# A change to a kernel

A Trainium2 kernel in raw Bass. Each change is traced through the code before it is run; then its result is given, and at the end why.

## The inputs

From the reference program:

~~~python
kernel_name = 'mk_decoder_postln_d1_seqx_r4_f9fe51'
~~~

The reference program's inputs, by name, type and shape:

~~~text
x: float32 [32, 100, 256]
ctx_1024: float32 [32, 361, 256]
mask_1xSxS2_ik1: int32 [1, 100, 361]
L0_attn_W_q: float32 [256, 256]
L0_attn_W_k: float32 [256, 256]
L0_attn_W_v: float32 [256, 256]
L0_attn_W_o: float32 [256, 256]
L0_attn_W_down_kv: float32 [256, 64]
L0_attn_W_up_k: float32 [64, 256]
L0_attn_W_up_v: float32 [64, 256]
L0_xattn_Wq: float32 [64, 256]
L0_xattn_bq: float32 [64]
L0_xattn_Wk: float32 [64, 256]
L0_xattn_bk: float32 [64]
L0_xattn_Wv: float32 [64, 256]
L0_xattn_bv: float32 [64]
L0_xattn_Wo: float32 [256, 64]
L0_xattn_bo: float32 [256]
L0_ffn_Wg: float32 [256, 16]
L0_ffn_bg: float32 [16]
L0_ffn_W1: float32 [16, 256, 1024]
L0_ffn_b1: float32 [16, 1024]
L0_ffn_W2: float32 [16, 1024, 256]
L0_ffn_b2: float32 [16, 256]
~~~

## The kernel

This version passes the check below. Parts that the changes do not touch are left out, as marked.

~~~python
from contextlib import ExitStack
import numpy as np
import concourse.bass as bass
from concourse import mybir
F32 = mybir.dt.float32
F32R = mybir.dt.float32r
I32 = mybir.dt.int32
U32 = mybir.dt.uint32
ALU = mybir.AluOpType
ACT = mybir.ActivationFunctionType
AX_X = mybir.AxisListType.X
P = 128
B, S, D = 32, 100, 256
DC = D // P
H, HD = 16, 16
HQ = 4
HP = P // HD
Q = H // HQ
STRIP = P // HQ
DL = 64
M = 361
MT = [(0, 128), (128, 128), (256, 105)]
DK = 64
E, HID = 16, 1024
HC = HID // P
T = B * S
CAP = -(-T // E)
HALF = CAP // 2
ROW = 260
GATE, TOK = D, D + 1
FAR = 1.0e6
MASKED = -1.0e30
EPS = 1e-5
LOOP0, LOOP1 = 4, 14
STEPS = 20
C_ID, C_DEC, C_TRI, C_HM, C_REV, C_TOK = 0, 128, 228, 328, 336, 368
C_ALL = 400
def constants():
    c = np.zeros((P, C_ALL), np.float32)
    i = np.arange(S)
    c[:, C_ID:C_ID + P] = np.eye(P)
    t = i.astype(np.float32)
    c[:S, C_DEC:C_DEC + S] = np.exp(np.float32(-0.01) * np.abs(t[:, None] - t[None, :])) / np.float32(16.0)
    c[:S, C_TRI:C_TRI + S] = i[:, None] <= i[None, :]
    c[:, C_HM:C_HM + HP] = np.arange(P)[:, None] // HD == np.arange(HP)[None, :]
    c[:, C_REV:C_REV + 2 * E] = np.tile(E - np.arange(E), 2)[None, :]
    c[:S, C_TOK:C_TOK + B] = i[:, None] + S * np.arange(B)[None, :]
    return c
def decoder_kernel(nc, a, out):
    ctx = ExitStack()
    with ctx:
        def sb(name, shape, dt=F32):
            return ctx.enter_context(nc.sbuf_tensor(name, shape, dt))
        def sem(name):
            return ctx.enter_context(nc.semaphore(name))
        bank = [ctx.enter_context(nc.psum_tensor(f"bank{i}", [P, 512], F32)) for i in range(8)]
        psS, psT, psO, M0, M1, M2 = bank[0:2], bank[2:4], bank[4], bank[5], bank[6], bank[7]
        psH, psX, psY = bank[0:4], bank[4], bank[5:7]
        cst = sb("cst", [P, C_ALL])
        ident = cst[:, C_ID:C_ID + P]
        dec = cst[0:S, C_DEC:C_DEC + S]
        tri = cst[0:S, C_TRI:C_TRI + S]
        hm = cst[:, C_HM:C_HM + HP]
        rev = cst[0:S, C_REV:C_REV + 2 * E].rearrange("p (s e) -> p s e", s=2)
        tok = cst[0:S, C_TOK:C_TOK + B]
        ones = sb("ones", [P, P])
# ... lines 67 to 87 left out
        xN = sb("xN", [S, 2, D])
        qh, ql = sb("qh", [P, DC, 2 * S], F32R), sb("ql", [P, DC, 2 * S], F32R)
        latT = sb("latT", [DL, 2 * S])
        kh, kl = sb("kh", [P, DC, S], F32R), sb("kl", [P, DC, S], F32R)
        kMh, kMl = sb("kMh", [P, 2, DC, HP, S], F32R), sb("kMl", [P, 2, DC, HP, S], F32R)
        vS = sb("vS", [S, 2, H, STRIP])
        onesS = sb("onesS", [S, 2, STRIP])
        space = sb("space", [P, H * S])
# ... lines 96 to 124 left out
        x3 = sb("x3", [S, 2, D])
# ... lines 126 to 155 left out
        slots = nc.dram_tensor("slots", [E * CAP, ROW], F32, kind="Internal").ap()
# ... lines 157 to 163 left out
        s_wc, s_q, s_lat, s_k, s_v, s_S, s_PT, s_PV, s_wo = map(
            sem, "s_wc s_q s_lat s_k s_v s_S s_PT s_PV s_wo".split())
        s_x1T, s_qh, s_kv, s_vh, s_B, s_BT, s_o, s_wo2, s_x2T, s_lg, s_cum = map(
            sem, "s_x1T s_qh s_kv s_vh s_B s_BT s_o s_wo2 s_x2T s_lg s_cum".split())
        s_bT, s_h, s_y = map(sem, "s_bT s_h s_y".split())
        e_q, e_v, e_exp, e_PT, e_x1T, e_qh, e_kv, e_vh, e_BT, e_B, e_o, e_x2T, e_le, e_row, e_x1, e_x2, e_x3 = map(
            sem, "e_q e_v e_exp e_PT e_x1T e_qh e_kv e_vh e_BT e_B e_o e_x2T e_le e_row e_x1 e_x2 e_x3".split())
        e_bT, e_h, e_hh, e_w2 = map(sem, "e_bT e_h e_hh e_w2".split())
        d_msk, d_wc, d_lat, d_k, d_max, d_rec, d_aT, d_z1, d_st1, d_mv1 = map(
            sem, "d_msk d_wc d_lat d_k d_max d_rec d_aT d_z1 d_st1 d_mv1".split())
        d_B, d_nm, d_rv, d_z2, d_st2, d_mv2, d_lg, d_st3, d_mv3 = map(
            sem, "d_B d_nm d_rv d_z2 d_st2 d_mv2 d_lg d_st3 d_mv3".split())
        d_lmax, d_ld, d_key, d_kmax, d_oh, d_pose, d_pos, d_base, d_slot, d_seen, d_den, d_row = map(
            sem, "d_lmax d_ld d_key d_kmax d_oh d_pose d_pos d_base d_slot d_seen d_den d_row".split())
        d_hl, d_w2 = sem("d_hl"), sem("d_w2")
        e_k, d_kl, d_ql, p_k = map(sem, "e_k d_kl d_ql p_k".split())
        d_h, d_yb, d_zf, d_stf, d_mvf, d_tok = map(sem, "d_h d_yb d_zf d_stf d_mvf d_tok".split())
        p_sub, p_row0, p_set, p_ve1, p_rs1, p_sh1, p_ve2, p_rs2, p_sh2, p_ve3, p_rs3, p_sh3 = map(
            sem, "p_sub p_row0 p_set p_ve1 p_rs1 p_sh1 p_ve2 p_rs2 p_sh2 p_ve3 p_rs3 p_sh3".split())
        p_vef, p_rsf, p_yo = map(sem, "p_vef p_rsf p_yo".split())
        o_empty = sem("o_empty")
        o_x3 = [sem(f"o_x3{i}") for i in range(2)]
# ... lines 186 to 188 left out
            def __init__(self, u, s):
                self.u, self.s = u, s
                self.peeled = isinstance(u, int)
            def live(self, k):
                return not self.peeled or 0 <= 2 * self.u + self.s - k < B
            def at(self, per, k, j):
                return self.u * (2 * per) + (per * (self.s - k) + j)
            def half_at(self, k):
                return self.u * 16 + (((self.s - k) // 2) + 1) * 16
            def par(self, k):
                return (self.s - k) % 2
            def pair_live(self, k):
                return not self.peeled or 0 <= self.u - k < B // 2
            def pair(self, k, per=1, j=1):
                return self.u * per + (j - k * per)
            def batch(self, k):
                return self.u * 2 + (self.s - k)
        def experts(eng, expert):
            for r in range(2):
                expert(0, r, r == 1, False, False)
            with eng.Fori(1, E // 2 - 1) as v:
                for r in range(2):
                    expert(v, r, True, True, False)
            for r in range(2):
                expert(E // 2 - 1, r, True, True, r == 1)
        def turns(eng, step):
            for u in range(LOOP0):
                for s in range(2):
                    step(Step(u, s))
            with eng.Fori(LOOP0, LOOP1) as u:
                for s in range(2):
                    step(Step(u, s))
            for u in range(LOOP1, STEPS):
                for s in range(2):
                    step(Step(u, s))
        N_W = 3
        N_LATE = 13
        N_SET = 11
        def waits(eng, *pairs):
            values = [v if isinstance(v, int) else eng.to_reg(v) for _, v in pairs]
            eng.wait_ge(l_w, 16 * N_W)
            for (s_, _), v in zip(pairs, values):
                eng.wait_ge(s_, v)
        block = ctx.enter_context(nc.Block())
        @block.sync
        def _(sp):
# ... lines 235 to 237 left out
            def load_xT(t0):
                sp.dma_start(xT[:, :, :], xT_v[:, :, bass.ds(t0, 2 * S)]).then_inc(l_xT, 16)
            def load_xN(b, i):
                sp.dma_start(xN[:, i, :], a["x"][bass.ds(b, 1), :, :].rearrange("o s d -> (o s) d")).then_inc(l_xN[i], 16)
            def load_cT(b, i):
                sp.dma_start(cT[:, i, :, :], ctx_v[:, :, bass.ds(b, 1), :].rearrange("p c o m -> p c (o m)")).then_inc(l_cT[i], 16)
            def load_w1(e, r):
                sp.dma_start(w1[:, r, :, :], a["w1"][bass.ds(e, 1), :, :].rearrange("o (c p) h -> p (o c) h", p=P)).then_inc(l_w1[r], 16)
            def load_w2(e, r):
                sp.dma_start(w2[:, r, :, :], a["w2"][bass.ds(e, 1), :, :].rearrange("o (c p) h -> p (o c) h", p=P)).then_inc(l_w2[r], 16)
            def load_b1(e, r):
                sp.dma_start(b1[:, r, :], a["b1"][bass.ds(e, 1), :, :].rearrange("o p j -> p (o j)")).then_inc(l_w1[r], 16)
            def load_b2(e, r):
                sp.dma_start(b2[:, r, :], a["b2"][bass.ds(e, 1), :].broadcast_to([HALF, D])).then_inc(l_bz[r], 16)
            def load_bx(e, r):
                sp.dma_start(bx[:, r, :, :], slots[bass.ds(e * CAP, CAP), :].rearrange("(i p) c -> p i c", p=HALF)).then_inc(l_bx[r], 16)
            def load_bz(e, r):
                sp.dma_start(bz[:, r, :, :], slots[bass.ds(e * CAP, CAP), :].rearrange("(i p) c -> p i c", p=HALF)).then_inc(l_bz[r], 16)
            n, sem_w = [0], [l_w]
            def w(dst, src):
                sp.dma_start(dst, src).then_inc(sem_w[0], 16)
                n[0] += 1
# ... lines 260 to 292 left out
                load_w2(r, r)
                load_b2(r, r)
            assert n[0] == N_W + N_LATE, n[0]
            def step(st):
                s = st.s
                if s == 1 and st.pair_live(-2):
                    sp.wait_ge(s_q, st.pair(-1))
                    load_xT(st.batch(-3) * S)
                if st.live(2) and st.live(0):
                    sp.wait_ge(d_z1, st.at(1, 2, 1))
                    load_xN(st.batch(0), s)
                if st.live(3) and st.live(1):
                    sp.wait_ge(s_kv, st.at(1, 3, 1))
                    load_cT(st.batch(1), st.par(1))
                if st.live(7):
                    sp.wait_ge(e_x3, st.at(1, 7, 1))
                    sp.dma_start(out_v[bass.ds(st.batch(7) * S, S), :], x3[:, st.par(7), :]).then_inc(o_x3[st.par(7)], 16)
            turns(sp, step)
            for i in range(2):
                sp.wait_ge(o_row[i], 16 * (B // 2))
            for r in range(2):
                load_bx(r, r)
                load_bz(r, r)
            def residual_rows(v, r):
                waits(sp, (d_zf, v * 4 + 2 * r), (d_tok, v * 2 + r))
                load_b2(v * 2 + (r + 1), 1 - r)
                load_bz(v * 2 + (r + 1), 1 - r)
# ... lines 320 to 341 left out
        def _(pe):
            mm = pe.matmul
            def wait_latest(*users):
                for there, s_, value in users:
                    if there:
                        pe.wait_ge(s_, value)
                        return
# ... lines 349 to 357 left out
            def project_latent(p):
                pe.wait_ge(l_xT, p * 16)
                for c in range(DC):
                    i = mm(M1[0:DL, 0:2 * S], wc[:, c, :], xT[:, c, :], start=c == 0, stop=c == DC - 1)
                i.then_inc(s_lat, 1)
            def project_q():
                for o in range(DC):
                    for c in range(DC):
                        i = mm(M2[:, o * 2 * S:(o + 1) * 2 * S], wq[:, c, o * P:(o + 1) * P], xT[:, c, :],
                               start=c == 0, stop=c == DC - 1)
                i.then_inc(s_q, 1)
            def project_k(half_):
                for o in range(DC):
                    i = mm(M0[:, o * S:(o + 1) * S], wuk[:, o * P:(o + 1) * P], latT[:, half_ * S:(half_ + 1) * S],
                           start=True, stop=True)
                i.then_inc(s_k, 1)
            def context_values(st, *bank_free):
                waits(pe, *bank_free)
                for m, (m0, mn) in enumerate(MT):
                    i = pe.transpose(M1[0:mn, m * DK:(m + 1) * DK], kvT[DK:2 * DK, m0:m0 + mn],
                                     ident[DK:2 * DK, DK:2 * DK])
                i.then_inc(s_vh, 1)
# ... lines 380 to 385 left out
            def project_v(half_, bank_):
                mm(bank_[0:S, 0:D], latT[:, half_ * S:(half_ + 1) * S], wuv[:, :], start=True, stop=True).then_inc(s_v, 1)
            def project_cross(st, k):
                pe.wait_ge(e_o, st.at(1, k, 1))
                mm(M1[0:S, 0:D], oT[:, :], xwo[:, :], start=True, stop=True).then_inc(s_wo2, 1)
            def cross_scores(st):
                pe.wait_ge(e_qh, st.at(1, 4, 1))
                if st.live(0):
                    pe.wait_ge(d_kl, st.at(1, 0, 1))
                mm(M0[0:S, 0:M], qhT[:, :], kvT[0:DK, :], start=True, stop=True).then_inc(s_B, 1)
            def slot0(st):
                s = st.s
                if st.live(3):
                    pe.wait_ge(l_cT[st.par(3)], st.half_at(3))
                    wait_latest((st.live(5), d_z2, st.at(1, 5, 1)),
                                (s == 0 and st.live(4), e_vh, st.at(1, 4, 1)), (s == 0 and st.pair_live(0), d_lat, st.pair(0)),
                                (st.live(1), e_v, st.at(1, 1, 1)))
                    for c in range(DC):
                        i = mm(M1[:, 0:M], xwkv[:, c, :], cT[:, st.par(3), c, :], start=c == 0, stop=c == DC - 1)
                    i.then_inc(s_kv, 1)
            def slot1(st):
# ... lines 407 to 421 left out
                if st.live(3):
                    pe.wait_ge(e_x1, st.at(1, 3, 1))
                    pe.wait_ge(e_kv, st.at(1, 3, 1))
                    for c in range(DC):
                        i = pe.transpose(M1[:, c * S:(c + 1) * S], x1[:, st.par(3), c * P:(c + 1) * P], ident[0:S, 0:S])
                    i.then_inc(s_x1T, 1)
            def slot2(st):
                s = st.s
                if s == 1 and st.pair_live(-1):
                    wait_latest((st.live(3), e_x1T, st.at(1, 3, 1)), (st.live(1), e_v, st.at(1, 1, 1)))
                    project_latent(st.pair(-1))
                if st.live(3):
                    if s == 0:
                        context_values(st, (e_x1T, st.at(1, 3, 1)))
                    else:
                        pe.wait_ge(e_x1T, st.at(1, 3, 1))
                    wait_latest((st.live(2), d_z1, st.at(1, 2, 1)), (True, d_B, st.at(1, 4, 1)))
                    for c in range(DC):
                        i = mm(M0[0:DK, 0:S], xwq[:, c, :], x1T[:, c, :], start=c == 0, stop=c == DC - 1)
                    i.then_inc(s_qh, 1)
                if s == 0 and st.pair_live(4):
                    pe.wait_ge(d_oh, st.pair(4))
                    wait_latest((st.live(6), e_x2T, st.at(1, 6, 1)), (st.pair_live(0), d_ql, st.pair(0)), (st.live(5), e_BT, st.at(1, 5, 1)),
                                (st.live(7), d_lg, st.at(1, 7, 1)), (st.pair_live(5), d_pose, st.pair(5)))
                    places = M2[0:S, E:3 * E]
                    mm(places, tri, oh[:, :, :], start=True, stop=False)
                    mm(places, ones[0:S, 0:S],
                       seen[:, :].rearrange("p (o e) -> p o e", o=1).broadcast_to([S, 2, E]), start=False, stop=False)
                    mm(M2[0:S, 2 * E:3 * E], ones[0:S, 0:S], oh[:, 0, :], start=False, stop=True).then_inc(s_cum, 1)
                if st.live(6):
                    pe.wait_ge(e_x2T, st.at(1, 6, 1))
                    for c in range(DC):
                        i = mm(M2[0:S, 0:E], x2T[:, c, :], wg[:, c, :], start=c == 0, stop=c == DC - 1)
                    i.then_inc(s_lg, 1)
            def slot3_early(st):
                s = st.s
                if st.live(-1):
                    if s == 1:
                        pe.wait_ge(d_lat, st.pair(-1))
                    wait_latest((st.live(3), e_qh, st.at(1, 3, 1)), (st.live(2), d_z1, st.at(1, 2, 1)),
                                (True, d_kl, st.at(1, 0, 1)))
                    project_k(1 - s)
                if s == 1 and st.live(3):
                    context_values(st, (d_lat, st.pair(-1)) if st.pair_live(-1) else (e_x1T, st.at(1, 3, 1)))
                if s == 0 and st.live(0):
                    wait_latest((st.live(3), e_vh, st.at(1, 3, 1)), (True, d_lat, st.pair(0)))
                    project_v(0, M1)
            def slot3(st):
                s = st.s
                if st.live(4):
                    pe.wait_ge(e_B, st.at(1, 4, 1))
                    wait_latest((s == 0 and st.pair_live(4), d_pose, st.pair(4)), (st.live(6), d_lg, st.at(1, 6, 1)),
                                (s == 1 and st.live(0), e_v, st.at(1, 0, 1)), (s == 0 and st.pair_live(0), d_ql, st.pair(0)),
                                (st.live(5), e_BT, st.at(1, 5, 1)))
                    for m, (m0, mn) in enumerate(MT):
                        i = pe.transpose(M2[0:mn, m * S:(m + 1) * S], pB[:, m0:m0 + mn], ident[0:S, 0:S])
                    i.then_inc(s_BT, 1)
# ... lines 479 to 499 left out
            def step(st):
                s = st.s
                for g, others in enumerate((slot0, slot1, slot2, slot3)):
                    if st.live(1):
                        pe.wait_ge(e_exp, st.at(Q, 1, g + 1))
                        if g >= 2 or st.live(2):
                            pe.wait_ge(e_PT, st.at(Q, 1, g - 1))
                        for j in range(HQ):
                            i = pe.transpose(psT[g % 2][0:S, j * S:(j + 1) * S], pr[:, g * HQ + j, :], ident[0:S, 0:S])
                        i.then_inc(s_PT, 1)
                    if g == 0 and s == 0 and st.live(4):
                        cross_scores(st)
                    if g == 0 and s == 1 and st.live(5):
                        project_cross(st, 5)
                    if g == 3:
                        slot3_early(st)
                    if st.live(0):
                        if g == 0:
                            if s == 0:
                                pe.wait_ge(d_ql, st.pair(0))
                            pe.wait_ge(d_k, st.at(1, 0, 1))
                        if g % 2 == 0:
                            pe.wait_ge(p_k, st.at(2, 0, 1 + g // 2))
                        if g >= 2 or st.live(1):
                            pe.wait_ge(d_max, st.at(Q, 0, g - 1))
                        c, h0 = g // 2, HQ * (g % 2)
                        for q_, k_, first, end in ((qh, kMh, True, False), (ql, kMh, False, False), (qh, kMl, False, True)):
                            i = mm(psS[g % 2][0:S, 0:HQ * S], q_[:, c, s * S:(s + 1) * S], k_[:, s, c, h0:h0 + HQ, :],
                                   start=first, stop=end)
                        i.then_inc(s_S, 1)
                    if g == 0 and s == 1 and st.live(4):
                        cross_scores(st)
                    others(st)
                    if st.live(1):
                        pe.wait_ge(e_PT, st.at(Q, 1, g + 1))
                        if g == 0:
                            pe.wait_ge(e_v, st.at(1, 1, 1))
                            if st.live(2):
                                pe.wait_ge(d_aT, st.at(1, 2, 1))
                        for k in range(2):
                            for j in range(HQ):
                                rows = slice(j * STRIP, (j + 1) * STRIP)
                                cols = slice((k * DC + g // 2) * S, (k * DC + g // 2 + 1) * S)
                                of = vS[:, st.par(1), g * HQ + j, :] if k == 0 else onesS[:, g % 2, :]
                                i = mm(psO[rows, cols], of, pT[:, g % 2, j, :], start=g == k == 0, stop=g == Q - 1 and k == 1,
                                       tile_position=(0, j * STRIP))
                        i.then_inc(s_PV, 1)
                ends(st)
# ... lines 548 to 550 left out
            def rows_in(r, loaded):
                pe.wait_ge(l_bx[r], loaded)
                for c in range(DC):
                    for i in range(2):
                        k = c * 2 + i
                        ins = pe.transpose(psX[:, k * HALF:(k + 1) * HALF], bx[:, r, i, c * P:(c + 1) * P], ident[0:HALF, 0:HALF])
                ins.then_inc(s_bT, 1)
# ... lines 558 to 593 left out
        def _(act):
            def copy(dst, src):
                return act.activation(dst, src, ACT.Copy)
            def put_q(p):
                act.wait_ge(s_q, p)
                copy(qh[:, :, :].rearrange("p c t -> p (c t)"), M2[:, 0:DC * 2 * S]).then_inc(e_q, 1)
            def put_k(n):
                act.wait_ge(s_k, n)
                if not isinstance(n, int) or n > 1:
                    act.wait_ge(d_k, n - 1)
                copy(kh[:, :, :].rearrange("p c t -> p (c t)"), M0[:, 0:DC * S]).then_inc(e_k, 1)
            def put_v(st, k, bank_):
                act.wait_ge(s_v, st.at(1, k, 1))
                for o in range(2):
                    i = copy(vS[:, st.par(k), :, :].rearrange("p (c o j) w -> p c o j w", c=DC, o=2)[:, :, o, :, o * HD:(o + 1) * HD],
                             bank_[0:S, 0:D].rearrange("p (c o j d) -> p c o j d", c=DC, o=2, j=HQ)[:, :, o, :, :])
                i.then_inc(e_v, 1)
            def normalise(dst, z, rs, s_sh, s_x, value, *free):
                waits(act, (s_sh, value), *free)
                act.activation(dst, z, ACT.Identity, bias=rs[:, 1:2], scale=rs[:, 0:1]).then_inc(s_x, 1)
            def put_context_values(st):
                act.wait_ge(s_vh, st.at(1, 3, 1))
                copy(vh[:, st.par(3), 0:2, 0:DK], M1[:, 0:2 * DK].rearrange("p (m d) -> p m d", m=2))
                copy(vh[0:MT[2][1], st.par(3), 2, 0:DK], M1[0:MT[2][1], 2 * DK:3 * DK]).then_inc(e_vh, 1)
            def probabilities(st, k, g):
                act.wait_ge(p_sub, st.at(Q, k, g + 1))
                if st.live(k + 1):
                    act.wait_ge(s_PT, st.at(Q, k + 1, g + 1))
                act.activation(pr[:, g * HQ:(g + 1) * HQ, :], sc[:, g * HQ:(g + 1) * HQ, :], ACT.Exp).then_inc(e_exp, 1)
            put_q(1)
            put_k(1)
            def step(st):
                s = st.s
                for g in range(Q):
# ... lines 628 to 645 left out
                    if g == 1:
# ... lines 647 to 658 left out
                        if st.live(7):
                            if st.live(9):
                                act.wait_ge(o_row[st.par(7)], st.half_at(9))
                            copy(row[:, st.par(7), 0:D], x2[:, st.par(7), :]).then_inc(e_row, 1)
                    if g == 2:
                        if st.live(3):
                            if s == 0:
                                put_context_values(st)
                            act.wait_ge(s_qh, st.at(1, 3, 1))
                            act.activation(qhT[:, :], M0[0:DK, 0:S], ACT.Identity, bias=xbq[:, :]).then_inc(e_qh, 1)
                    if g == 3:
                        if st.live(-1):
                            put_k(st.at(1, -1, 1))
                        if s == 1 and st.live(3):
                            put_context_values(st)
                        if s == 0 and st.live(0):
                            put_v(st, 0, M1)
                        if st.live(4):
# ... lines 677 to 697 left out
            def rows_in(n, r):
                act.wait_ge(s_bT, n)
                copy(bxT[:, r, :, :].rearrange("p c t -> p (c t)"), psX[:, 0:DC * CAP]).then_inc(e_bT, 1)
# ... lines 701 to 723 left out
        def _(dve):
            def normal_stats(z, stats, moments, s_z, n_z, s_st, s_mv, value):
                dve.wait_ge(s_z, n_z)
                dve.bn_stats(stats, z).then_inc(s_st, 1)
                waits(dve, (s_st, value))
                dve.bn_aggr(moments, stats).then_inc(s_mv, 1)
            dve.wait_ge(s_wc, 1)
            dve.tensor_copy(wc[:, :, :].rearrange("p c l -> p (c l)"), M0[:, 0:DC * DL]).then_inc(d_wc, 1)
            def put_latent(p):
                dve.wait_ge(s_lat, p)
                dve.tensor_copy(latT[:, :], M1[0:DL, 0:2 * S]).then_inc(d_lat, 1)
            def put_low_queries(p):
                dve.wait_ge(e_q, p)
                dve.tensor_tensor(ql[:, :, :].rearrange("p c t -> p (c t)"), M2[:, 0:DC * 2 * S],
                                  qh[:, :, :].rearrange("p c t -> p (c t)").bitcast(F32), ALU.subtract).then_inc(d_ql, 1)
            def put_keys(n, i):
                dve.wait_ge(e_k, n)
                if not isinstance(n, int) or n > 1:
                    dve.wait_ge(p_k, n * 2 - 2)
                dve.tensor_tensor(kl[:, :, :].rearrange("p c t -> p (c t)"), M0[:, 0:DC * S],
                                  kh[:, :, :].rearrange("p c t -> p (c t)").bitcast(F32), ALU.subtract).then_inc(d_kl, 1)
                dve.tensor_tensor(kMh[:, i, :, :, :],
                                  kh[:, :, :].bitcast(F32).rearrange("p c (o t) -> p c o t", o=1).broadcast_to([P, DC, HP, S]),
                                  hm.rearrange("p (o h q) -> p o h q", o=1, q=1).broadcast_to([P, DC, HP, S]),
                                  ALU.mult).then_inc(d_k, 1)
            def masked_scores(st):
                waits(dve, (s_B, st.at(1, 4, 1)), *[(e_B, st.at(1, 5, 1))] * st.live(5))
                dve.tensor_tensor_reduce(sB[:, :], M0[0:S, 0:M], msk[:, :], 1.0, -3.0e38, ALU.add, ALU.max,
                                         mxB[:, :]).then_inc(d_B, 1)
                dve.wait_ge(d_B, st.at(1, 4, 1))
                dve.tensor_scalar(nmB[:, :], mxB[:, :], -0.125, None, ALU.mult).then_inc(d_nm, 1)
            def second_residual(st, k):
                dve.wait_ge(e_B, st.at(1, k, 1))
                dve.reciprocal(rvB[:, :], rsB[:, st.par(k):st.par(k) + 1]).then_inc(d_rv, 1)
                dve.wait_ge(d_rv, st.at(1, k, 1))
                dve.wait_ge(s_wo2, st.at(1, k, 1))
                if st.live(k + 1):
                    dve.wait_ge(e_x2, st.at(1, k + 1, 1))
                dve.scalar_tensor_tensor(out=z2[:, :], in0=M1[0:S, 0:D], scalar=rvB[:, :], in1=x1[:, st.par(k), :],
                                         op0=ALU.mult, op1=ALU.add).then_inc(d_z2, 1)
            def second_stats(st, k):
                normal_stats(z2[:, :], st2[:, :], mv2[:, :], d_z2, st.at(1, k, 1), d_st2, d_mv2, st.at(1, k, 1))
            put_latent(1)
            dve.wait_ge(l_w, 16 * N_W)
            put_low_queries(1)
            put_keys(1, 0)
            dve.wait_ge(l_late, 16 * N_LATE)
            dve.tensor_scalar(msk[:, :], mski[:, :], 0.0, MASKED, ALU.is_equal, ALU.mult).then_inc(d_msk, 1)
            def step(st):
                s = st.s
                if s == 0 and st.live(4):
                    masked_scores(st)
                for g in range(Q):
                    if st.live(0):
                        waits(dve, (s_S, st.at(Q, 0, g + 1)), *[(e_exp, st.at(Q, 1, g + 1))] * st.live(1))
                        for j in range(HQ):
                            h = g * HQ + j
# ... lines 781 to 785 left out
                    if g == 1 and st.live(2):
                        dve.wait_ge(s_wo, st.at(1, 2, 1))
                        dve.wait_ge(l_xN[st.par(2)], st.half_at(2))
                        if st.live(3):
                            dve.wait_ge(e_x1, st.at(1, 3, 1))
                        dve.tensor_tensor(z1[:, :], M0[0:S, 0:D], xN[:, st.par(2), :], ALU.add).then_inc(d_z1, 1)
                        normal_stats(z1[:, :], st1[:, :], mv1[:, :], d_z1, st.at(1, 2, 1), d_st1, d_mv1, st.at(1, 2, 1))
                    if g == 1 and s == 1 and st.pair_live(-1):
                        dve.wait_ge(s_v, st.at(1, 0, 1))
                        put_latent(st.pair(-1))
                    if g == 2 and st.live(6):
                        dve.wait_ge(s_lg, st.at(1, 6, 1))
                        dve.tensor_tensor(lg[:, s, :], M2[0:S, 0:E], bg[:, :], ALU.add).then_inc(d_lg, 1)
                        if st.live(7):
                            dve.wait_ge(p_sh3, st.at(1, 7, 1))
                        normal_stats(x2[:, s, :], st3[:, :], mv3[:, :], e_x2, st.at(1, 6, 1), d_st3, d_mv3, st.at(1, 6, 1))
                    if g == 2 and s == 0 and st.pair_live(4):
# ... lines 803 to 824 left out
                        dve.reciprocal(row[:, :, GATE:GATE + 1], den[:, :].rearrange("p (s o) -> p s o", o=1)).then_inc(d_row, 1)
                        dve.tensor_copy(row[:, :, TOK:TOK + 1],
                                        tok[:, bass.ds(st.batch(8), 2)].rearrange("p (s o) -> p s o", o=1)).then_inc(d_row, 1)
                    if g == 2 and st.live(-1):
                        if st.live(1):
                            dve.wait_ge(s_S, st.at(Q, 1, Q))
                        put_keys(st.at(1, -1, 1), 1 - s)
                if s == 0 and st.live(4):
                    second_residual(st, 4)
                if st.live(1):
                    dve.wait_ge(s_PV, st.at(Q, 1, Q))
                    dve.reciprocal(rec[:, :], psO[:, DC * S:2 * DC * S]).then_inc(d_rec, 1)
                    dve.wait_ge(d_rec, st.at(1, 1, 1))
                    if st.live(2):
# ... lines 839 to 885 left out
            def finish(v, r, more):
                n, k = v * 2 + r, 1 - r
                dve.wait_ge(l_bz[k], v * 32 + 32 * r)
                if more:
                    dve.wait_ge(o_yo[k][1], v * 16 + (16 * r - 16))
                    dve.wait_ge(o_yo[k][0], v * 16 + (16 * r - 16))
                dve.tensor_copy(toki[:, k, :].rearrange("p (i o) -> p i o", o=1), bz[:, k, :, TOK:TOK + 1]).then_inc(d_tok, 1)
                dve.wait_ge(s_y, n)
                if more:
                    dve.wait_ge(d_zf, v * 4 + (2 * r - 2))
                dve.tensor_tensor(yb[:, :, :], psY[k][0:HALF, :].rearrange("p (i d) -> p i d", i=2),
                                  b2[:, k, :].rearrange("p (o d) -> p o d", o=1).broadcast_to([HALF, 2, D]),
                                  ALU.add).then_inc(d_yb, 1)
                dve.wait_ge(d_yb, n)
                if more:
                    dve.wait_ge(p_yo, v * 4 + (2 * r - 2))
                for i in range(2):
                    dve.scalar_tensor_tensor(out=zf[:, i, :], in0=yb[:, i, :], scalar=bz[:, k, i, GATE:GATE + 1],
                                             in1=bz[:, k, i, 0:D], op0=ALU.mult, op1=ALU.add).then_inc(d_zf, 1)
                for i in range(2):
                    dve.wait_ge(d_zf, v * 4 + (2 * r - 1 + i))
                    dve.bn_stats(stf[:, i, :], zf[:, i, :]).then_inc(d_stf, 1)
                for i in range(2):
                    waits(dve, (d_stf, v * 4 + (2 * r - 1 + i)))
                    dve.bn_aggr(mvf[:, i, :], stf[:, i, :]).then_inc(d_mvf, 1)
            experts(dve, expert)
            finish(E // 2, 0, True)
        @block.gpsimd
        def _(pool):
            pool.memset(ones[:, :], 1.0).then_inc(p_set, 1)
            pool.memset(half[:, :], -0.5).then_inc(p_set, 1)
            pool.memset(epst[:, :], EPS).then_inc(p_set, 1)
            pool.memset(seen[:, :], 0.0).then_inc(p_set, 1)
            pool.memset(vS[:, :, :, :], 0.0).then_inc(p_set, 1)
            pool.memset(onesS[:, :, :], 0.0).then_inc(p_set, 1)
            for k in range(2):
                pool.wait_ge(p_set, 6)
# ... lines 923 to 928 left out
            def scale_and_shift(mv, ve, rs, s_mv, s_ve, s_rs, s_sh, value, used):
                pool.wait_ge(s_mv, value)
                pool.tensor_tensor(ve[:, :], mv[:, 1:2], epst[0:S, 0:1], ALU.add).then_inc(s_ve, 1)
                pool.wait_ge(s_ve, value)
                if used is not None:
                    pool.wait_ge(used, value - 1)
                pool.tensor_tensor(rs[:, 0:1], ve[:, :], half[0:S, 0:1], ALU.pow).then_inc(s_rs, 1)
                waits(pool, (s_rs, value))
                pool.tensor_scalar(rs[:, 1:2], mv[:, 0:1], rs[:, 0:1], -1.0, ALU.mult, ALU.mult).then_inc(s_sh, 1)
            def put_low_keys(st, k, c):
                waits(pool, (d_kl, st.at(1, k, 1)), *[(s_S, st.at(Q, k + 2, Q))] * st.live(k + 2))
                i = st.par(k)
                pool.tensor_tensor(kMl[:, i, c, :, :],
                                   kl[:, c, :].bitcast(F32).rearrange("p (o t) -> p o t", o=1).broadcast_to([P, HP, S]),
                                   hm.rearrange("p (h q) -> p h q", q=1).broadcast_to([P, HP, S]),
                                   ALU.mult).then_inc(p_k, 1)
            def dispatch(st):
                waits(pool, (d_row, st.pair(4, 2, 2)), (d_slot, st.pair(4)), (o_empty, 16), (p_row0, 1))
                pool.indirect_dma_start(slots, bass.IndirectOffsetOnAxis(ap=slot[:, st.s:st.s + 1].bitcast(U32), axis=0),
                                        row[:, st.s, :], None, bounds_check=E * CAP - 1,
                                        oob_is_err=False).then_inc(o_row[st.s], 16)
            def step(st):
                s = st.s
                for g in range(Q):
                    if g == 2 and st.live(2):
                        scale_and_shift(mv1, ve1, rs1, d_mv1, p_ve1, p_rs1, p_sh1, st.at(1, 2, 1), e_x1 if st.live(3) else None)
                    if g == 1 and s == 1 and st.pair_live(4):
                        dispatch(st)
                    if g == (1 if s == 0 else 2) and st.live(5):
                        scale_and_shift(mv2, ve2, rs2, d_mv2, p_ve2, p_rs2, p_sh2, st.at(1, 5, 1), e_x2 if st.live(6) else None)
                    if g == 3 and st.live(-1):
                        put_low_keys(st, -1, 0)
                    if st.live(0):
                        pool.wait_ge(d_max, st.at(Q, 0, g + 1))
                        quad = sc[:, g * HQ:(g + 1) * HQ, :]
                        pool.tensor_tensor(quad, quad,
                                           mx[:, g * HQ:(g + 1) * HQ].rearrange("p (h o) -> p h o", o=1).broadcast_to([S, HQ, S]),
                                           ALU.subtract).then_inc(p_sub, 1)
                if st.live(-1):
                    put_low_keys(st, -1, 1)
                if st.live(6):
                    scale_and_shift(mv3, ve3, rs3, d_mv3, p_ve3, p_rs3, p_sh3, st.at(1, 6, 1), e_x3 if st.live(7) else None)
                if s == 0 and st.pair_live(4):
                    dispatch(st)
            for c in range(DC):
                put_low_keys(Step(0, 0), 0, c)
            turns(pool, step)
            out_v = out.rearrange("b s d -> (b s) d")
            for i in range(2):
                pool.wait_ge(o_x3[i], 16 * (B // 2))
            def expert(v, r, old1, old2, last):
                m = v * 4 + 2 * r
# ... lines 981 to 1011 left out
def kernel(**inputs):
# ... lines 1013 to 1016 left out
    aps = {k: nc.dram_tensor(f"in_{k}", v.shape, mybir.dt.from_np(v.dtype), kind="ExternalInput").ap()
           for k, v in arrays.items()}
    out = nc.dram_tensor("out_0", (B, S, D), F32, kind="ExternalOutput").ap()
# ... lines 1020 to 1023 left out
~~~

## The check

Each version is built for the chip and then run in the instruction-level simulator with its race detector on. The run must end, and the outputs must be finite and agree with the reference within bounds. A version can fail by a data race, a semaphore race, a deadlock, NaN or inf, wrong values, a read of memory that it has not written, or a refusal by the build. The simulator fills memory that was never written with NaN and refuses most reads of bytes that still belong to an earlier tile.

## Change 1, to the kernel above

~~~diff
--- before.py
+++ after.py
@@ -60,7 +60,6 @@
         ident = cst[:, C_ID:C_ID + P]
         dec = cst[0:S, C_DEC:C_DEC + S]
         tri = cst[0:S, C_TRI:C_TRI + S]
-        hm = cst[:, C_HM:C_HM + HP]
         rev = cst[0:S, C_REV:C_REV + 2 * E].rearrange("p (s e) -> p s e", s=2)
         tok = cst[0:S, C_TOK:C_TOK + B]
         ones = sb("ones", [P, P])
@@ -88,8 +87,9 @@
         xN = sb("xN", [S, 2, D])
         qh, ql = sb("qh", [P, DC, 2 * S], F32R), sb("ql", [P, DC, 2 * S], F32R)
         latT = sb("latT", [DL, 2 * S])
-        kh, kl = sb("kh", [P, DC, S], F32R), sb("kl", [P, DC, S], F32R)
-        kMh, kMl = sb("kMh", [P, 2, DC, HP, S], F32R), sb("kMl", [P, 2, DC, HP, S], F32R)
+        khl = sb("khl", [P, DC, 2, S], F32R)
+        kh, kl = khl[:, :, 0, :], khl[:, :, 1, :]
+        kM = sb("kM", [P, 2, DC, 2, HP, S], F32R)
         vS = sb("vS", [S, 2, H, STRIP])
         onesS = sb("onesS", [S, 2, STRIP])
         space = sb("space", [P, H * S])
@@ -169,17 +169,17 @@
         e_q, e_v, e_exp, e_PT, e_x1T, e_qh, e_kv, e_vh, e_BT, e_B, e_o, e_x2T, e_le, e_row, e_x1, e_x2, e_x3 = map(
             sem, "e_q e_v e_exp e_PT e_x1T e_qh e_kv e_vh e_BT e_B e_o e_x2T e_le e_row e_x1 e_x2 e_x3".split())
         e_bT, e_h, e_hh, e_w2 = map(sem, "e_bT e_h e_hh e_w2".split())
-        d_msk, d_wc, d_lat, d_k, d_max, d_rec, d_aT, d_z1, d_st1, d_mv1 = map(
-            sem, "d_msk d_wc d_lat d_k d_max d_rec d_aT d_z1 d_st1 d_mv1".split())
+        d_msk, d_wc, d_lat, d_max, d_rec, d_aT, d_z1, d_st1, d_mv1 = map(
+            sem, "d_msk d_wc d_lat d_max d_rec d_aT d_z1 d_st1 d_mv1".split())
         d_B, d_nm, d_rv, d_z2, d_st2, d_mv2, d_lg, d_st3, d_mv3 = map(
             sem, "d_B d_nm d_rv d_z2 d_st2 d_mv2 d_lg d_st3 d_mv3".split())
         d_lmax, d_ld, d_key, d_kmax, d_oh, d_pose, d_pos, d_base, d_slot, d_seen, d_den, d_row = map(
             sem, "d_lmax d_ld d_key d_kmax d_oh d_pose d_pos d_base d_slot d_seen d_den d_row".split())
         d_hl, d_w2 = sem("d_hl"), sem("d_w2")
-        e_k, d_kl, d_ql, p_k = map(sem, "e_k d_kl d_ql p_k".split())
+        e_k, d_kl, d_ql, l_k = map(sem, "e_k d_kl d_ql l_k".split())
         d_h, d_yb, d_zf, d_stf, d_mvf, d_tok = map(sem, "d_h d_yb d_zf d_stf d_mvf d_tok".split())
-        p_sub, p_row0, p_set, p_ve1, p_rs1, p_sh1, p_ve2, p_rs2, p_sh2, p_ve3, p_rs3, p_sh3 = map(
-            sem, "p_sub p_row0 p_set p_ve1 p_rs1 p_sh1 p_ve2 p_rs2 p_sh2 p_ve3 p_rs3 p_sh3".split())
+        p_sub, p_zero, p_row0, p_set, p_ve1, p_rs1, p_sh1, p_ve2, p_rs2, p_sh2, p_ve3, p_rs3, p_sh3 = map(
+            sem, "p_sub p_zero p_row0 p_set p_ve1 p_rs1 p_sh1 p_ve2 p_rs2 p_sh2 p_ve3 p_rs3 p_sh3".split())
         p_vef, p_rsf, p_yo = map(sem, "p_vef p_rsf p_yo".split())
         o_empty = sem("o_empty")
         o_x3 = [sem(f"o_x3{i}") for i in range(2)]
@@ -293,20 +293,29 @@
                 load_w2(r, r)
                 load_b2(r, r)
             assert n[0] == N_W + N_LATE, n[0]
+            def lay_out_keys(st, k):
+                waits(sp, (d_kl, st.at(1, k, 1)), *[(s_S, st.at(Q, k + 2, Q))] * st.live(k + 2))
+                for h in range(HP):
+                    rows = slice(h * HD, (h + 1) * HD)
+                    sp.dma_start(kM[rows, st.par(k), :, :, h, :].bitcast(F32), khl[rows, :, :, :].bitcast(F32)).then_inc(l_k, 16)
             def step(st):
                 s = st.s
+                if st.live(7):
+                    sp.wait_ge(e_x3, st.at(1, 7, 1))
+                    sp.dma_start(out_v[bass.ds(st.batch(7) * S, S), :], x3[:, st.par(7), :]).then_inc(o_x3[st.par(7)], 16)
+                if st.live(3) and st.live(1):
+                    sp.wait_ge(s_kv, st.at(1, 3, 1))
+                    load_cT(st.batch(1), st.par(1))
+                if st.live(2) and st.live(0):
+                    sp.wait_ge(d_z1, st.at(1, 2, 1))
+                    load_xN(st.batch(0), s)
+                if st.live(-1):
+                    lay_out_keys(st, -1)
                 if s == 1 and st.pair_live(-2):
                     sp.wait_ge(s_q, st.pair(-1))
                     load_xT(st.batch(-3) * S)
-                if st.live(2) and st.live(0):
-                    sp.wait_ge(d_z1, st.at(1, 2, 1))
-                    load_xN(st.batch(0), s)
-                if st.live(3) and st.live(1):
-                    sp.wait_ge(s_kv, st.at(1, 3, 1))
-                    load_cT(st.batch(1), st.par(1))
-                if st.live(7):
-                    sp.wait_ge(e_x3, st.at(1, 7, 1))
-                    sp.dma_start(out_v[bass.ds(st.batch(7) * S, S), :], x3[:, st.par(7), :]).then_inc(o_x3[st.par(7)], 16)
+            sp.wait_ge(p_zero, 1)
+            lay_out_keys(Step(0, 0), 0)
             turns(sp, step)
             for i in range(2):
                 sp.wait_ge(o_row[i], 16 * (B // 2))
@@ -390,8 +399,6 @@
                 mm(M1[0:S, 0:D], oT[:, :], xwo[:, :], start=True, stop=True).then_inc(s_wo2, 1)
             def cross_scores(st):
                 pe.wait_ge(e_qh, st.at(1, 4, 1))
-                if st.live(0):
-                    pe.wait_ge(d_kl, st.at(1, 0, 1))
                 mm(M0[0:S, 0:M], qhT[:, :], kvT[0:DK, :], start=True, stop=True).then_inc(s_B, 1)
             def slot0(st):
                 s = st.s
@@ -422,19 +429,17 @@
                 if st.live(3):
                     pe.wait_ge(e_x1, st.at(1, 3, 1))
                     pe.wait_ge(e_kv, st.at(1, 3, 1))
+                    if s == 1 and st.pair_live(-1):
+                        pe.wait_ge(d_lat, st.pair(-1))
                     for c in range(DC):
                         i = pe.transpose(M1[:, c * S:(c + 1) * S], x1[:, st.par(3), c * P:(c + 1) * P], ident[0:S, 0:S])
                     i.then_inc(s_x1T, 1)
             def slot2(st):
                 s = st.s
-                if s == 1 and st.pair_live(-1):
-                    wait_latest((st.live(3), e_x1T, st.at(1, 3, 1)), (st.live(1), e_v, st.at(1, 1, 1)))
-                    project_latent(st.pair(-1))
                 if st.live(3):
-                    if s == 0:
-                        context_values(st, (e_x1T, st.at(1, 3, 1)))
-                    else:
-                        pe.wait_ge(e_x1T, st.at(1, 3, 1))
+                    context_values(st, (e_x1T, st.at(1, 3, 1)))
+                    if st.live(-1):
+                        pe.wait_ge(d_kl, st.at(1, -1, 1))
                     wait_latest((st.live(2), d_z1, st.at(1, 2, 1)), (True, d_B, st.at(1, 4, 1)))
                     for c in range(DC):
                         i = mm(M0[0:DK, 0:S], xwq[:, c, :], x1T[:, c, :], start=c == 0, stop=c == DC - 1)
@@ -453,16 +458,17 @@
                     for c in range(DC):
                         i = mm(M2[0:S, 0:E], x2T[:, c, :], wg[:, c, :], start=c == 0, stop=c == DC - 1)
                     i.then_inc(s_lg, 1)
+            def next_latents(st):
+                wait_latest((st.live(3), e_kv, st.at(1, 3, 1)), (st.live(1), e_v, st.at(1, 1, 1)))
+                project_latent(st.pair(-1))
+            def next_keys(st):
+                if st.s == 1:
+                    pe.wait_ge(d_lat, st.pair(-1))
+                wait_latest((st.live(2), d_z1, st.at(1, 2, 1)), (st.live(4), d_B, st.at(1, 4, 1)),
+                            (True, d_kl, st.at(1, 0, 1)))
+                project_k(1 - st.s)
             def slot3_early(st):
                 s = st.s
-                if st.live(-1):
-                    if s == 1:
-                        pe.wait_ge(d_lat, st.pair(-1))
-                    wait_latest((st.live(3), e_qh, st.at(1, 3, 1)), (st.live(2), d_z1, st.at(1, 2, 1)),
-                                (True, d_kl, st.at(1, 0, 1)))
-                    project_k(1 - s)
-                if s == 1 and st.live(3):
-                    context_values(st, (d_lat, st.pair(-1)) if st.pair_live(-1) else (e_x1T, st.at(1, 3, 1)))
                 if s == 0 and st.live(0):
                     wait_latest((st.live(3), e_vh, st.at(1, 3, 1)), (True, d_lat, st.pair(0)))
                     project_v(0, M1)
@@ -511,20 +517,22 @@
                         cross_scores(st)
                     if g == 0 and s == 1 and st.live(5):
                         project_cross(st, 5)
+                    if g == 1 and s == 1 and st.pair_live(-1):
+                        next_latents(st)
+                    if g == 2 and st.live(-1):
+                        next_keys(st)
                     if g == 3:
                         slot3_early(st)
                     if st.live(0):
                         if g == 0:
                             if s == 0:
                                 pe.wait_ge(d_ql, st.pair(0))
-                            pe.wait_ge(d_k, st.at(1, 0, 1))
-                        if g % 2 == 0:
-                            pe.wait_ge(p_k, st.at(2, 0, 1 + g // 2))
+                            pe.wait_ge(l_k, st.at(16 * HP, 0, 16 * HP))
                         if g >= 2 or st.live(1):
                             pe.wait_ge(d_max, st.at(Q, 0, g - 1))
                         c, h0 = g // 2, HQ * (g % 2)
-                        for q_, k_, first, end in ((qh, kMh, True, False), (ql, kMh, False, False), (qh, kMl, False, True)):
-                            i = mm(psS[g % 2][0:S, 0:HQ * S], q_[:, c, s * S:(s + 1) * S], k_[:, s, c, h0:h0 + HQ, :],
+                        for q_, k_, first, end in ((qh, 0, True, False), (ql, 0, False, False), (qh, 1, False, True)):
+                            i = mm(psS[g % 2][0:S, 0:HQ * S], q_[:, c, s * S:(s + 1) * S], kM[:, s, c, k_, h0:h0 + HQ, :],
                                    start=first, stop=end)
                         i.then_inc(s_S, 1)
                     if g == 0 and s == 1 and st.live(4):
@@ -600,8 +608,8 @@
             def put_k(n):
                 act.wait_ge(s_k, n)
                 if not isinstance(n, int) or n > 1:
-                    act.wait_ge(d_k, n - 1)
-                copy(kh[:, :, :].rearrange("p c t -> p (c t)"), M0[:, 0:DC * S]).then_inc(e_k, 1)
+                    act.wait_ge(l_k, n * (16 * HP) - 16 * HP)
+                copy(kh, M0[:, 0:DC * S].rearrange("p (c t) -> p c t", c=DC)).then_inc(e_k, 1)
             def put_v(st, k, bank_):
                 act.wait_ge(s_v, st.at(1, k, 1))
                 for o in range(2):
@@ -661,16 +669,13 @@
                                 act.wait_ge(o_row[st.par(7)], st.half_at(9))
                             copy(row[:, st.par(7), 0:D], x2[:, st.par(7), :]).then_inc(e_row, 1)
                     if g == 2:
+                        if st.live(-1):
+                            put_k(st.at(1, -1, 1))
                         if st.live(3):
-                            if s == 0:
-                                put_context_values(st)
+                            put_context_values(st)
                             act.wait_ge(s_qh, st.at(1, 3, 1))
                             act.activation(qhT[:, :], M0[0:DK, 0:S], ACT.Identity, bias=xbq[:, :]).then_inc(e_qh, 1)
                     if g == 3:
-                        if st.live(-1):
-                            put_k(st.at(1, -1, 1))
-                        if s == 1 and st.live(3):
-                            put_context_values(st)
                         if s == 0 and st.live(0):
                             put_v(st, 0, M1)
                         if st.live(4):
@@ -736,16 +741,10 @@
                 dve.wait_ge(e_q, p)
                 dve.tensor_tensor(ql[:, :, :].rearrange("p c t -> p (c t)"), M2[:, 0:DC * 2 * S],
                                   qh[:, :, :].rearrange("p c t -> p (c t)").bitcast(F32), ALU.subtract).then_inc(d_ql, 1)
-            def put_keys(n, i):
+            def put_low_keys(n):
                 dve.wait_ge(e_k, n)
-                if not isinstance(n, int) or n > 1:
-                    dve.wait_ge(p_k, n * 2 - 2)
-                dve.tensor_tensor(kl[:, :, :].rearrange("p c t -> p (c t)"), M0[:, 0:DC * S],
-                                  kh[:, :, :].rearrange("p c t -> p (c t)").bitcast(F32), ALU.subtract).then_inc(d_kl, 1)
-                dve.tensor_tensor(kMh[:, i, :, :, :],
-                                  kh[:, :, :].bitcast(F32).rearrange("p c (o t) -> p c o t", o=1).broadcast_to([P, DC, HP, S]),
-                                  hm.rearrange("p (o h q) -> p o h q", o=1, q=1).broadcast_to([P, DC, HP, S]),
-                                  ALU.mult).then_inc(d_k, 1)
+                dve.tensor_tensor(kl, M0[:, 0:DC * S].rearrange("p (c t) -> p c t", c=DC), kh.bitcast(F32),
+                                  ALU.subtract).then_inc(d_kl, 1)
             def masked_scores(st):
                 waits(dve, (s_B, st.at(1, 4, 1)), *[(e_B, st.at(1, 5, 1))] * st.live(5))
                 dve.tensor_tensor_reduce(sB[:, :], M0[0:S, 0:M], msk[:, :], 1.0, -3.0e38, ALU.add, ALU.max,
@@ -766,7 +765,7 @@
             put_latent(1)
             dve.wait_ge(l_w, 16 * N_W)
             put_low_queries(1)
-            put_keys(1, 0)
+            put_low_keys(1)
             dve.wait_ge(l_late, 16 * N_LATE)
             dve.tensor_scalar(msk[:, :], mski[:, :], 0.0, MASKED, ALU.is_equal, ALU.mult).then_inc(d_msk, 1)
             def step(st):
@@ -774,6 +773,11 @@
                 if s == 0 and st.live(4):
                     masked_scores(st)
                 for g in range(Q):
+                    if g == 1 and s == 1 and st.pair_live(-1):
+                        dve.wait_ge(s_v, st.at(1, 0, 1))
+                        put_latent(st.pair(-1))
+                    if g == 2 and st.live(-1):
+                        put_low_keys(st.at(1, -1, 1))
                     if st.live(0):
                         waits(dve, (s_S, st.at(Q, 0, g + 1)), *[(e_exp, st.at(Q, 1, g + 1))] * st.live(1))
                         for j in range(HQ):
@@ -790,9 +794,6 @@
                             dve.wait_ge(e_x1, st.at(1, 3, 1))
                         dve.tensor_tensor(z1[:, :], M0[0:S, 0:D], xN[:, st.par(2), :], ALU.add).then_inc(d_z1, 1)
                         normal_stats(z1[:, :], st1[:, :], mv1[:, :], d_z1, st.at(1, 2, 1), d_st1, d_mv1, st.at(1, 2, 1))
-                    if g == 1 and s == 1 and st.pair_live(-1):
-                        dve.wait_ge(s_v, st.at(1, 0, 1))
-                        put_latent(st.pair(-1))
                     if g == 2 and st.live(6):
                         dve.wait_ge(s_lg, st.at(1, 6, 1))
                         dve.tensor_tensor(lg[:, s, :], M2[0:S, 0:E], bg[:, :], ALU.add).then_inc(d_lg, 1)
@@ -825,10 +826,6 @@
                         dve.reciprocal(row[:, :, GATE:GATE + 1], den[:, :].rearrange("p (s o) -> p s o", o=1)).then_inc(d_row, 1)
                         dve.tensor_copy(row[:, :, TOK:TOK + 1],
                                         tok[:, bass.ds(st.batch(8), 2)].rearrange("p (s o) -> p s o", o=1)).then_inc(d_row, 1)
-                    if g == 2 and st.live(-1):
-                        if st.live(1):
-                            dve.wait_ge(s_S, st.at(Q, 1, Q))
-                        put_keys(st.at(1, -1, 1), 1 - s)
                 if s == 0 and st.live(4):
                     second_residual(st, 4)
                 if st.live(1):
@@ -912,6 +909,7 @@
             finish(E // 2, 0, True)
         @block.gpsimd
         def _(pool):
+            pool.memset(kM[:, :, :, :, :, :].bitcast(F32), 0.0).then_inc(p_zero, 1)
             pool.memset(ones[:, :], 1.0).then_inc(p_set, 1)
             pool.memset(half[:, :], -0.5).then_inc(p_set, 1)
             pool.memset(epst[:, :], EPS).then_inc(p_set, 1)
@@ -935,13 +933,6 @@
                 pool.tensor_tensor(rs[:, 0:1], ve[:, :], half[0:S, 0:1], ALU.pow).then_inc(s_rs, 1)
                 waits(pool, (s_rs, value))
                 pool.tensor_scalar(rs[:, 1:2], mv[:, 0:1], rs[:, 0:1], -1.0, ALU.mult, ALU.mult).then_inc(s_sh, 1)
-            def put_low_keys(st, k, c):
-                waits(pool, (d_kl, st.at(1, k, 1)), *[(s_S, st.at(Q, k + 2, Q))] * st.live(k + 2))
-                i = st.par(k)
-                pool.tensor_tensor(kMl[:, i, c, :, :],
-                                   kl[:, c, :].bitcast(F32).rearrange("p (o t) -> p o t", o=1).broadcast_to([P, HP, S]),
-                                   hm.rearrange("p (h q) -> p h q", q=1).broadcast_to([P, HP, S]),
-                                   ALU.mult).then_inc(p_k, 1)
             def dispatch(st):
                 waits(pool, (d_row, st.pair(4, 2, 2)), (d_slot, st.pair(4)), (o_empty, 16), (p_row0, 1))
                 pool.indirect_dma_start(slots, bass.IndirectOffsetOnAxis(ap=slot[:, st.s:st.s + 1].bitcast(U32), axis=0),
@@ -956,22 +947,16 @@
                         dispatch(st)
                     if g == (1 if s == 0 else 2) and st.live(5):
                         scale_and_shift(mv2, ve2, rs2, d_mv2, p_ve2, p_rs2, p_sh2, st.at(1, 5, 1), e_x2 if st.live(6) else None)
-                    if g == 3 and st.live(-1):
-                        put_low_keys(st, -1, 0)
                     if st.live(0):
                         pool.wait_ge(d_max, st.at(Q, 0, g + 1))
                         quad = sc[:, g * HQ:(g + 1) * HQ, :]
                         pool.tensor_tensor(quad, quad,
                                            mx[:, g * HQ:(g + 1) * HQ].rearrange("p (h o) -> p h o", o=1).broadcast_to([S, HQ, S]),
                                            ALU.subtract).then_inc(p_sub, 1)
-                if st.live(-1):
-                    put_low_keys(st, -1, 1)
                 if st.live(6):
                     scale_and_shift(mv3, ve3, rs3, d_mv3, p_ve3, p_rs3, p_sh3, st.at(1, 6, 1), e_x3 if st.live(7) else None)
                 if s == 0 and st.pair_live(4):
                     dispatch(st)
-            for c in range(DC):
-                put_low_keys(Step(0, 0), 0, c)
             turns(pool, step)
             out_v = out.rearrange("b s d -> (b s) d")
             for i in range(2):
~~~

### Trace

1. Hunks in order.
- `hm` view removed.
- `kh`, `kl` become views of `khl [P, DC, 2, S]`; `kMh`, `kMl` merge into `kM [P, 2, DC, 2, HP, S]`, all F32R.
- Semaphores: `d_k`, `p_k` go; `l_k`, `p_zero` come.
- SP: new `lay_out_keys`, 8 DMAs `khl` to `kM`, each `l_k` +16; step reordered; prologue waits `p_zero`.
- PE `cross_scores` (M0) loses its `d_kl` wait.
- PE slot1: `d_lat` wait before the x1 transposes into M1. Slot2: `project_latent` leaves, `context_values` (M1) for both s, `d_kl` wait before the M0 write.
- PE `next_latents` (M1, g=1) replaces the `project_latent` part of slot2, and `next_keys` (M0, g=2) replaces the `project_k` part of slot3_early.
- PE scores wait `l_k`, read `kM`.
- ACT `put_k` waits `l_k`, moves to g=2; `put_context_values` at g=2 always.
- DVE `put_low_keys` replaces `put_keys`; it and `put_latent` move to the top of g=2 and g=1.
- Pool: `kM` memset with `p_zero`; its `put_low_keys` is removed.

2. Counting. With n = 2u+s, `at(per,k,j)` = per·(n−k)+j. Stage k handles batch n−k.

3. Space and legality. `kM` is 2·2·2·8·100·4 = 25600 B per partition, equal to `kMh` plus `kMl`; `khl` is 1600 B as before. No growth. The DMA views both sides through `.bitcast(F32)`, so dtypes match and the cast rule (GpSimd only) of the Trainium skill, "DMA: Bandwidth & Descriptors", is met on SP. Per partition the destination has 4 runs (c, hi/lo) of 400 B at stride 800 elements, partitions from dim 0 only. Whether the builder accepts a float32r matmul operand written through an F32 view by a DMA and a memset, the Trainium skill does not say; the question stays open as a build risk.

4. Values in `kM`. Is every byte written? The memset zeroes all of it, and `sp.wait_ge(p_zero, 1)` precedes the first DMA. DMA h writes rows 16h..16h+15 of head slot h, which is where `hm` was 1. The matmul index `kM[:, s, c, k_, h0:h0+HQ, :]` matches the layout, and `par(-1)` = 1−s is the s of step n+1. The zeros stay, so the scores equal the old ones.

5. `l_k` counts. Each batch adds 128. PE waits 128(n+1): 128 at n=0, 4096 at n=31; SP issues the prologue plus steps 0..30, 32 batches, 4096. ACT `put_k(n+2)` waits 128(n+1). Can a later batch fill an earlier threshold? Batch b+1's DMAs need `d_kl` ≥ b+2, behind `e_k` ≥ b+2, behind ACT's wait `l_k` ≥ 128(b+1). So ACT's wait is met by batches 0..b alone, in full. PE's wait for 128(b+1) at step b, g=0 precedes `project_k` of batch b+1 at g=2, which carries `s_k`, so later increments follow that wait too. Only whole multiples of 128 are awaited. Closed by that chain.

6. `khl` and `kM` reuse. ACT overwrites `kh` only after `l_k` shows the previous DMAs complete, which also follows DVE's read of `kh` through `d_kl`. DVE's `kl` write follows `e_k`. The `kM` slot of batch n+1 was last read by scores of n−1: `(s_S, st.at(Q, k + 2, Q))` = 4n covers all four groups. At n=0 no reader exists.

7. M0 in step n≥4: `cross_scores` (g=0), the `s_wo` projection, `project_k` (g=2), `xwq` matmul (slot2), then the next `cross_scores`. The `s_wo` projection lies in lines left out (slot1 or ends). `next_keys` waits `d_z1` n−1, DVE's read of that projection; for s=0 `masked_scores` precedes it on DVE. For s=1 the `d_B` read sits in unprinted DVE lines; the printed slot2 wait of the passing code uses the same `d_z1` value before its M0 write at g=2. The `xwq` write waits `d_kl` n+2, after ACT and DVE read the keys. `cross_scores` at step n waits `e_qh` n−3, from step n−1, whose `s_qh` matmul followed `d_kl` n+1. That covers the removed wait; `live(4)` at n implies `live(3)` at n−1. At n=31, `live(-1)` is false and the keys were cleared at step 30.

8. M0 early. n=0: wait `d_kl` 1, the prologue. n=1: `d_kl` 2. n=2: `d_z1` 1; was the `s_wo` write at n=2 ordered after the key read of step 1 (`d_kl` 3)? PE at step 2, g=0 waits `l_k` 384, behind SP's `d_kl` ≥ 3. A projection at the end of step 1 would precede that wait; DVE reads it at g=1 of step 2, and that line is unseen, so it is left undecided. At n=3 `l_k` 512 does the same work.

9. M1, s=1, n≥5: `project_cross` (g=0), kv in slot0 after `d_z2`, `project_latent` (g=1) after `e_kv` n−2, x1 transposes after `d_lat`, `context_values` after `e_x1T`. The next step's kv waits `d_z2` n−4 only (first live entry at step n+1); is `e_vh` of step n covered? In step n, ACT runs `put_context_values` before the `qhT` activation, but `cross_scores` at g=0 of step n+1 (s=0) waits `e_qh` n−2, issued after those copies. ACT's queue is strict FIFO by the Trainium skill, "PSUM — Partial Sum Buffer", and the copies' reads precede that increment. The old order at g=3 differed; the new one is covered by `e_qh`. For s=0, `project_v(0, M1)` still waits `e_vh`. At n=1, `next_latents` waits `e_v` 1, the read of `project_v(0)`; at n=3, `e_kv` 1. Slot1's hidden lines are not judged.

10. `latT` overwrite. `put_latent` waits `s_v` n+1 and `s_lat`. `project_k(1)` at step n−1 precedes the latent matmul on PE, and matmuls complete in program order per the same page. `s_v` n+1 must now arrive before g=1 scores handling on DVE rather than after; its producer is unprinted. If it came after PE's new slot1 `d_lat` wait, a cycle would form. The old DVE wait at g=1 had `d_lat` needed only at g=3, so this is open; ACT's `put_v` and slot3's `e_v` wait at s=1 do not place it.

11. SP order. Step n now waits `e_x3`, `s_kv`, `d_z1`, `d_kl` n+2, then `s_q`. `l_k` for step n+1 sits behind `e_x3` n−6, `s_kv` n−2, `d_z1` n−1, all produced within step n or earlier, unless `e_x3` needs step n+1's scores; its ACT line is unprinted. `load_xT` overwrites `xT` after `s_q` pair(−1); `project_latent` of that pair moved earlier, so it remains ahead of `project_q` wherever it was before. `load_xN` for step n is needed at n+2. `l_xT` for `project_latent` at step n comes from SP step n−2, which needs `s_q` from that step only.

12. Deadlock on g=2. PE `next_keys` needs `d_z1` n−1 (DVE g=1) and `d_lat`. ACT `put_k` needs `s_k`; DVE `put_low_keys` precedes the g=2 max and needs `e_k`; PE slot2 needs `d_kl`. ACT reaches `put_k` after unprinted g=2 lines that may wait on `p_sub` or `s_PT`; if they needed `d_max` of g=2 of stage 0, DVE would block. PE's g=2 transposes need `e_exp` of stage 1, g=2, produced earlier, so exponentials appear to lag, and no printed line closes a cycle.

13. Weighing. The printed lines show no unordered access and no count mismatch. The riskiest new access is the DMA into `kM` against the score matmuls, closed by the `s_S` wait in `lay_out_keys` and `pe.wait_ge(l_k, st.at(16 * HP, 0, 16 * HP))`. Open risks rest on unseen lines (deadlock, steps 10 and 12) or on the builder (float32r written through an F32 view, partition slices starting at 16h). The forecast is a pass.

Verdict before the run: it passes the check (chance of passing: 52 in 100).

### Result

The version passed the check.

## Why change 1 passed

A near version was refused by the build:

~~~text
AssertionError: memset: ap has dtype dt.float32r, which MEMSET cannot write (the compiler back end fails NEFF generation with NCC_IXCG864, an ISA check); memset a float32 bitcast of the access pattern instead, ap.bitcast(dt.float32), which fills it with the constant's float32 bits (a float32r matmul truncates the low 12 mantissa bits of whatever the tile holds)
  line 1005, in kernel: decoder_kernel(nc, aps, out)
  line 910, in decoder_kernel: @block.gpsimd
  line 912, in _: pool.memset(kM[:, :, :, :, :, :], 0.0).then_inc(p_zero, 1)
~~~

From that version to this one:

~~~diff
--- before.py
+++ after.py
@@ -910,5 +910,5 @@
         @block.gpsimd
         def _(pool):
-            pool.memset(kM[:, :, :, :, :, :], 0.0).then_inc(p_zero, 1)
+            pool.memset(kM[:, :, :, :, :, :].bitcast(F32), 0.0).then_inc(p_zero, 1)
             pool.memset(ones[:, :], 1.0).then_inc(p_set, 1)
             pool.memset(half[:, :], -0.5).then_inc(p_set, 1)
~~~

The change replaces the products with `hm` by a `kM` that is zeroed once; `lay_out_keys` then fills only rows 16h to 16h+15 of head slot h. The score matmuls read all 128 partitions, so the other 112 rows of each slot depend on the Pool memset, ordered before the first DMA by `sp.wait_ge(p_zero, 1)`.

`kM` is declared `F32R`. The rule comes from the message: MEMSET cannot write `dt.float32r` (`NCC_IXCG864`), and a float32 bitcast of the access pattern is the accepted form. The near version wrote `pool.memset(kM[:, :, :, :, :, :], 0.0)` and the build stopped on that line; this version adds `.bitcast(F32)`, the only difference. Zero is unchanged by the truncation of 12 mantissa bits that the message describes.

The DMA views both sides as `F32`. The Trainium skill, "DMA: Bandwidth & Descriptors", states that a float32r destination always casts and that casts belong to GpSimd; no run of the form without that bitcast is shown.

Ordering rests on the code. Eight DMAs add 128 to `l_k` per batch, PE and `put_k` wait for 128(n+1), and the next batch's DMAs follow both waits through `s_k`, `e_k` and `d_kl`. The `s_S` wait at 4n frees the `kM` slot. Behaviour on a chip was not run.

The trace in hindsight. Steps 4 to 6 decided the ordering; their counts hold. Step 3 left the F32 view of `kM` as a build risk, whereas on the memset that view is what the builder demands.

Step 9 is false in "The next step's kv waits `d_z2` n−4": at step n+1, `st.at(1, 5, 1)` is n−3. Its closure by `e_qh` n−2 stands. Step 11 lists SP's waits incompletely: `lay_out_keys` also waits `s_S` 4n, and `load_xT` now stands last in SP's step, behind all the earlier waits of that step as well as `s_q`.

Steps 7, 8, 10, 11 and 12 rested on left-out lines: the `s_wo` and `s_v` producers, the `d_B` read at s=1, `e_x3`, and ACT's lines before `put_k`. The result settles for the build and the simulator that the F32 views and the slices at 16h are accepted, and that no deadlock or M0 race appeared.

To carry over. When a change adds a new writer to a tile declared `F32R`, check the dtype of the view it writes through: the builder refuses a memset on float32r and accepts it on `.bitcast(F32)`. Where several DMAs share one semaphore, check that the next batch cannot be issued before a wait for the full count has passed.
